# A change to a kernel

A Trainium2 kernel in raw Bass for eight cores. Each change is traced through the code before it is run; then its result is given, and at the end why.

## The inputs

From the reference program:

~~~python
kernel_name = 'mk_seq_preln_d1_jaxref_1024_8365d5'
def setup_inputs(seed: int = 0):
    np.random.seed(seed)
    _w = jnp.asarray
    def _L0_attn_setup():
        import jax, jax.numpy as jnp
        import numpy as np
        HEADS = 16
        DIMS = [64, 64, 64, 64]
        EPS = 0.0001
        P_POW = 2
        def _cdist(Q, K):
            q2 = jnp.sum(Q * Q, axis=-1)
            k2 = jnp.sum(K * K, axis=-1)
            qk = jnp.einsum('hbtd,hbsd->hbts', Q, K)
            d2 = q2[..., :, None] + k2[..., None, :] - 2.0 * qk
            return jnp.sqrt(jnp.maximum(d2, 0.0))
        key = jax.random.key(seed)
        ks = jax.random.split(key, 4)
        b, t, d_in = (2, 2048, 1024)
        d_proj = HEADS * sum(DIMS)
        X = jax.random.normal(ks[0], (b, t, d_in), dtype=jnp.float32)
        W_in = jax.random.normal(ks[1], (d_in, d_proj), dtype=jnp.float32) * d_in ** (-0.5)
        b_in = jnp.zeros((d_proj,), dtype=jnp.float32)
        W_out = jax.random.normal(ks[2], (HEADS * DIMS[2], d_in), dtype=jnp.float32) * (HEADS * DIMS[2]) ** (-0.5)
        b_out = jnp.zeros((d_in,), dtype=jnp.float32)
        return {'X': X, 'W_in': W_in, 'b_in': b_in, 'W_out': W_out, 'b_out': b_out}
    _L0_attn_in = _L0_attn_setup()
    def _L0_ffn_setup():
        import jax, jax.numpy as jnp
        import numpy as np
        key = jax.random.key(seed)
        kx, kw = jax.random.split(key)
        x = jax.random.normal(kx, (32, 4096, 1024), dtype=jnp.float32)
        weight = jax.random.normal(kw, (1024, 1024), dtype=jnp.float32) * 0.01
        return {'x': x, 'weight': weight}
    _L0_ffn_in = _L0_ffn_setup()
    _d = {
        "L0_attn_X": _L0_attn_in["X"],
        "L0_attn_W_in": _L0_attn_in["W_in"],
        "L0_attn_b_in": _L0_attn_in["b_in"],
        "L0_attn_W_out": _L0_attn_in["W_out"],
        "L0_attn_b_out": _L0_attn_in["b_out"],
        "L0_ffn_weight": _L0_ffn_in["weight"],
    }
    _x0 = _d["L0_attn_X"]
    _d["L0_attn_X"] = jax.random.normal(jax.random.fold_in(jax.random.key(seed), 1), (4, 4096, 1024), dtype=_x0.dtype)
    del _x0
    return _d
~~~

## The kernel

This version passes the check below.

~~~python
import contextlib
import numpy as np
import concourse.bass as bass
import concourse.mybir as mybir
from concourse.bass_utils import run_bass_kernel_spmd
from concourse.alu_op_type import AluOpType as ALU
AF = mybir.ActivationFunctionType
F32 = mybir.dt.float32
BF16 = mybir.dt.bfloat16
B, T, D = 4, 4096, 1024
HEADS = 16
TOWN = 2048
SLEN = 4096
NPAIR = HEADS // 2
NCH = D // 128
NT = SLEN // 128
NTO = TOWN // 128
EPS = 1e-4
LNEPS = 1e-5
NU = HEADS * 64
UPP = 128
NACC = HEADS * 4
GPP = 24
YB = 5
LAG = 7
SQD = 2
B0 = 3
DRAIN = 48
VROW = NT * 192
def unit(u):
    h = u // 64
    return h, (u // 16) % 4, u % 16
def build_nc():
    nc = bass.Bass("TRN2", target_bir_lowering=False)
    x_h = nc.dram_tensor("x", [SLEN, D], F32, kind="ExternalInput").ap()
    wkq_h = nc.dram_tensor("w_kq", [NPAIR, 128, NCH * 256], F32, kind="ExternalInput").ap()
    wvg_h = nc.dram_tensor("w_vg", [NPAIR, 128, NCH * 256], F32, kind="ExternalInput").ap()
    bias_h = nc.dram_tensor("b_kqvg", [128, 4 * NPAIR], F32, kind="ExternalInput").ap()
    wout_h = nc.dram_tensor("w_out", [128, NCH * D], F32, kind="ExternalInput").ap()
    bout_h = nc.dram_tensor("b_out", [128, D], F32, kind="ExternalInput").ap()
    wffn_h = nc.dram_tensor("w_ffn", [128, NCH * D], F32, kind="ExternalInput").ap()
    identb_h = nc.dram_tensor("identb", [128, 128], BF16, kind="ExternalInput").ap()
    cst_h = nc.dram_tensor("cst", [128, 4], F32, kind="ExternalInput").ap()
    esum_h = nc.dram_tensor("esum", [128, 36], F32, kind="ExternalInput").ap()
    y_h = nc.dram_tensor("y", [TOWN, D], F32, kind="ExternalOutput").ap()
    base = nc.sbuf_base
    top = [((base + 63) // 64) * 64]
    def at(name, shape, dtype, offset):
        return nc.alloc_sbuf_tensor_at(name, shape, dtype, offset=offset)
    def place(nbytes):
        o = top[0]
        top[0] += nbytes
        return o
    o_xnt = place(65536)
    o_st = place(12288)
    o_w = place(8192)
    o_v = [place(2 * VROW), place(2 * VROW)]
    o_k = [place(8192), place(8192)]
    o_q = [place(4096), place(4096)]
    o_h = place(28672)
    o_yr = place(YB * 8192)
    o_sq = place(4096)
    o_se = place(2048)
    o_vt = place(1024)
    o_bias = place(128)
    o_bq2 = place(32)
    o_ident = place(256)
    o_cst = place(32)
    o_esum = place(160)
    o_lns = place(128)
    XnT = at("XnT", [128, NCH * SLEN], BF16, o_xnt)
    st = at("st", [128, SLEN + TOWN], BF16, o_st)
    Wkq = at("Wkq", [128, NCH * 256], BF16, o_w)
    Wvg = at("Wvg", [128, NCH * 256], BF16, o_w + 4096)
    Vs = [at(f"Vs{i}", [128, VROW], BF16, o_v[i]) for i in range(2)]
    Kh = [at(f"Kh{i}", [68, SLEN], BF16, o_k[i]) for i in range(2)]
    Qh = [at(f"Qh{i}", [68, TOWN], BF16, o_q[i]) for i in range(2)]
    Hp = [at(f"Hp{i}", [128, TOWN], BF16, o_h + 4096 * i) for i in range(NPAIR - 1)]
    Hp.append(at("Hp7", [128, TOWN], BF16, o_xnt + 61440))
    yr = at("yr", [128, YB * 2048], F32, o_yr)
    wr = [at(f"wr{i}", [128, 1024], BF16, o_yr + 4096 * i) for i in range(2 * YB)]
    sq = at("sq", [128, 1024], F32, o_sq)
    hl = at("hl", [24, 1024], BF16, o_sq)
    sE = at("sE", [128, 512], F32, o_se)
    vt = at("vt", [128, 512], BF16, o_vt)
    bias = at("bias", [128, 4 * NPAIR], F32, o_bias)
    bq2 = at("bq2", [128, 1], F32, o_bq2)
    ident = at("ident", [128, 128], BF16, o_ident)
    cst = at("cst", [128, 4], F32, o_cst)
    esum = at("esum", [128, 36], F32, o_esum)
    nc.const_aps.register(F32, EPS, cst[:, 0:1])
    nc.const_aps.register(F32, LNEPS, cst[:, 1:2])
    nc.const_aps.register(F32, EPS * EPS, cst[:, 2:3])
    xst = [at(f"xst{i}", [128, D], F32, o_yr + 4096 * i) for i in range(4)]
    xn = [at(f"xn{i}", [128, D], BF16, o_yr + 16384 + 2048 * i) for i in range(2)]
    bns = [at(f"bns{i}", [128, 12], F32, o_yr + 20480 + 64 * i) for i in range(2)]
    mv = [at(f"mv{i}", [128, 2], F32, o_lns + 32 * i) for i in range(2)]
    rs = [at(f"rs{i}", [128, 1], F32, o_lns + 64 + 32 * i) for i in range(2)]
    woutb = at("woutb", [128, NCH * D], BF16, o_xnt)
    wffn = at("wffn", [128, NCH * D], F32, o_xnt + 16384)
    sgn = at("sgn", [128, NCH * D], BF16, o_yr + 16384)
    xt = [at(f"xt{i}", [128, D], F32, o_st + 4096 * i) for i in range(NTO)]
    boutb = at("boutb", [128, D], F32, o_yr + 12288)
    xn2 = [at(f"xn2{i}", [128, D], BF16, o_yr + 2048 * i) for i in range(2)]
    xn2T = [at(f"xn2T{i}", [128, D], BF16, o_yr + 4096 + 2048 * i) for i in range(2)]
    bns2 = [at(f"bns2{i}", [128, 12], F32, o_yr + 8192 + 64 * i) for i in range(2)]
    es = contextlib.ExitStack()
    pS = [es.enter_context(nc.psum_tensor(f"pS{i}", [128, 1024], F32)) for i in range(2)]
    pA = [es.enter_context(nc.psum_tensor(f"pA{i}", [128, 512], F32)) for i in range(2)]
    pp = es.enter_context(nc.psum_tensor("pp", [128, 1024], F32))
    ppb = [pp[:, 0:512], pp[:, 512:1024]]
    pT0 = [pS[0][:, 0:512].bitcast(BF16), pS[0][:, 512:1024].bitcast(BF16)]
    pT1 = [pA[0][:].bitcast(BF16), pA[1][:].bitcast(BF16)]
    def sem(name):
        return es.enter_context(nc.semaphore(name))
    s_cst = sem("cst_loaded")
    s_xld = [sem(f"x_loaded{i}") for i in range(4)]
    s_ms = sem("ones_set")
    s_bn = sem("bn")
    s_rstd = sem("rstd")
    s_xn = sem("xn")
    s_pt = sem("pt")
    s_xnt = sem("xnt")
    s_wkq = sem("wkq_loaded")
    s_wvg = sem("wvg_loaded")
    s_pp = sem("proj_done")
    s_e0 = sem("first_pair_evac")
    s_v0 = sem("first_pair_v")
    s_ppf = sem("proj_evac")
    s_vt = sem("v_transposed")
    s_v = sem("v_ready")
    s_kc = sem("k_copied")
    s_bq = sem("bq2")
    s_ksq = sem("k_squared")
    s_ksum = sem("k_summed")
    s_hl = sem("hl")
    s_kq = [sem("kq0"), sem("kq1")]
    s_S = sem("scores")
    s_p1 = sem("p1")
    s_p2 = sem("p2")
    s_p3 = sem("p3")
    s_sq = sem("squares")
    s_av = sem("av")
    s_se = sem("rowinv")
    s_n = sem("normalised")
    s_h = sem("h_done")
    s_wo = sem("wout_loaded")
    s_wf = sem("wffn_loaded")
    s_bo = sem("bout_loaded")
    s_xt = [sem(f"xt_loaded{i}") for i in range(NTO)]
    s_xb = sem("xb")
    s_sg = sem("sgn")
    s_o = sem("outproj")
    s_x1 = sem("x1")
    s_bn2 = sem("bn2")
    s_rstd2 = sem("rstd2")
    s_xn2 = sem("xn2")
    s_pt2 = sem("pt2")
    s_x2t = sem("x2t")
    s_f = sem("ffn")
    s_y = sem("y_done")
    s_out = sem("stored")
    def pro_group(t):
        n, i = t // 4 - 1, t % 4
        if n < 0 or n > 7:
            return None
        if n < 4:
            return "KVQG"[i], n
        return ("KV"[i], n) if i < 2 else None
    PRO = [pro_group(t) for t in range(NT + 5)]
    PRO_IDX = {}
    for g in PRO:
        if g is not None:
            PRO_IDX[g] = len(PRO_IDX)
    PRO_ORDER = [g for g in PRO if g is not None]
    PRO_V = [g for g in PRO if g is not None and g[0] == "V"]
    PRO_SUMS = [g for g in PRO if g is not None and g[0] in "KQ"]
    def row_of(kind, n):
        return n if kind == "K" else 8 + n
    def group_of(gi):
        if gi < 8:
            return "K", gi
        if gi < 12:
            return "Q", gi - 8
        if gi < 20:
            return "V", gi - 12
        return "G", gi - 20
    def sync_prog(sync):
        sync.dma_start(out=cst[:], in_=cst_h).then_inc(s_cst, 16)
        sync.dma_start(out=ident[:], in_=identb_h).then_inc(s_cst, 16)
        for t in range(NT):
            if t >= 4:
                sync.wait_ge(s_xn, t - 3)
            sync.dma_start(out=xst[t % 4][:], in_=x_h[t * 128:(t + 1) * 128, :]).then_inc(s_xld[t % 4], 16)
            if t == 3:
                sync.dma_start(out=bias[:], in_=bias_h).then_inc(s_cst, 16)
                sync.dma_start(out=esum[:], in_=esum_h).then_inc(s_cst, 16)
        for q in range(NPAIR):
            for hp in range(2):
                a0 = 64 * hp
                if q >= 1:
                    sync.wait_ge(s_ppf, GPP * (q - 1) + 12)
                    sync.wait_ge(s_S, UPP * (q - 1) + 64 * (hp + 1))
                else:
                    sync.wait_ge(s_e0, GPP)
                    sync.wait_ge(s_ms, 6)
                sync.dma_start(out=Kh[hp][0:64, :], in_=st[a0:a0 + 64, 0:SLEN]).then_inc(s_kq[hp], 16)
                sync.dma_start(out=Qh[hp][0:64, :], in_=st[a0:a0 + 64, SLEN:SLEN + TOWN]).then_inc(s_kq[hp], 16)
                sync.wait_ge(s_hl, 2 * q + 2)
                for part in range(2):
                    c0 = part * 512
                    sync.dma_start(out=Kh[hp][64 + part:65 + part, :].rearrange("o (g n) -> o g n", n=512),
                                   in_=hl[12 * hp:12 * hp + 8, c0:c0 + 512]).then_inc(s_kq[hp], 16)
                    sync.dma_start(out=Qh[hp][66 + part:67 + part, :].rearrange("o (g n) -> o g n", n=512),
                                   in_=hl[12 * hp + 8:12 * hp + 12, c0:c0 + 512]).then_inc(s_kq[hp], 16)
        sync.wait_ge(s_ppf, GPP * (NPAIR - 1))
        sync.dma_start(out=wffn[:], in_=wffn_h).then_inc(s_wf, 16)
        sync.wait_ge(s_kq[0], 96 * NPAIR)
        sync.wait_ge(s_kq[1], 96 * NPAIR)
        for t in range(7):
            if t == 5:
                sync.wait_ge(s_av, UPP * (NPAIR - 1))
            sync.dma_start(out=xt[t][:], in_=x_h[t * 128:(t + 1) * 128, :]).then_inc(s_xt[t], 16)
        sync.wait_ge(s_S, NU)
        sync.wait_ge(s_av, NU)
        sync.dma_start(out=boutb[:], in_=bout_h).then_inc(s_bo, 16)
        for t in range(7, NTO):
            sync.dma_start(out=xt[t][:], in_=x_h[t * 128:(t + 1) * 128, :]).then_inc(s_xt[t], 16)
        for t in range(NTO):
            sync.wait_ge(s_y, 2 * t + 2)
            sync.dma_start(out=y_h[t * 128:(t + 1) * 128, :], in_=xt[t][:]).then_inc(s_out, 16)
        sync.wait_ge(s_out, 16 * NTO)
    def tensor_prog(tensor):
        def project(kind, n, dst, c):
            w = Wkq if kind in "KQ" else Wvg
            j0 = c * 256 + (0 if kind in "KV" else 128)
            return tensor.matmul(dst, w[:, j0:j0 + 128], XnT[:, c * SLEN + n * 512:c * SLEN + (n + 1) * 512],
                                 start=(c == 0), stop=(c == NCH - 1))
        def turn_v(dst):
            for k in range(4):
                i = tensor.transpose(dst.bitcast(BF16)[:, k * 128:(k + 1) * 128],
                                     vt[:, k * 128:(k + 1) * 128], ident[:])
            i.then_inc(s_vt, 1)
        def rowsum(dst, m, row):
            tensor.matmul(dst[0:24, :], esum[:, 11 - row:35 - row], sq[:, (m % 2) * 512:(m % 2) * 512 + 512],
                          start=(m == 0), stop=(m == 11)).then_inc(s_ksum, 1)
        tensor.wait_ge(s_cst, 64)
        for t in range(NT + 3):
            if t < NT:
                tensor.wait_ge(s_xn, t + 1)
                if t >= 2:
                    tensor.wait_ge(s_xnt, t - 1)
                for c in range(NCH):
                    i = tensor.transpose(pT0[t % 2][:, c * 128:(c + 1) * 128],
                                         xn[t % 2][:, c * 128:(c + 1) * 128], ident[:])
                i.then_inc(s_pt, 1)
            if PRO[t] is not None:
                kind, n = PRO[t]
                k = PRO_IDX[PRO[t]]
                tensor.wait_ge(s_wkq, 16)
                tensor.wait_ge(s_wvg, 16)
                tensor.wait_ge(s_xnt, 4 * n + 4)
                if k >= 2:
                    tensor.wait_ge(s_e0, k - 1)
                if k >= 2 and PRO_ORDER[k - 2] in PRO_V:
                    tensor.wait_ge(s_v0, PRO_V.index(PRO_ORDER[k - 2]) + 1)
                for c in range(NCH):
                    i = project(kind, n, ppb[k % 2], c)
                i.then_inc(s_pp, 1)
            if t >= 1 and PRO[t - 1] in PRO_V:
                k = PRO_IDX[PRO[t - 1]]
                tensor.wait_ge(s_e0, k + 1)
                turn_v(ppb[k % 2])
            if t >= 4 and PRO[t - 4] in PRO_SUMS:
                m = PRO_SUMS.index(PRO[t - 4])
                tensor.wait_ge(s_ksq, m + 1)
                rowsum(pA[0], m, row_of(*PRO[t - 4]))
        tensor.wait_ge(s_ksq, 12)
        rowsum(pA[0], 11, row_of(*PRO_SUMS[11]))
        def scores(u):
            h, qc, g = unit(u)
            hp = h % 2
            if u % 64 == 0:
                tensor.wait_ge(s_kq[hp], 96 * (h // 2 + 1))
            if u >= 2:
                tensor.wait_ge(s_p2, u - 1)
            else:
                tensor.wait_ge(s_xnt, NT)
            for k in range(2):
                s = 2 * g + k
                i = tensor.matmul(pS[u % 2][:, k * 512:(k + 1) * 512],
                                  Kh[hp][:, s * 128:(s + 1) * 128],
                                  Qh[hp][:, qc * 512:(qc + 1) * 512], start=True, stop=True)
            i.then_inc(s_S, 1)
        def splice(q, j):
            g0 = GPP * (q - 1)
            if 0 <= j < 48:
                gi, quarter = j // 4, j % 4
                kind, n = group_of(gi)
                if quarter == 0:
                    if gi == 0:
                        tensor.wait_ge(s_wkq, 16 * (q + 1))
                        tensor.wait_ge(s_hl, 2 * q)
                    if q >= 2 or gi >= 2:
                        tensor.wait_ge(s_ppf, g0 + max(0, gi - 1))
                    else:
                        tensor.wait_ge(s_v0, 8)
                for c in range(2 * quarter, 2 * quarter + 2):
                    i = project(kind, n, ppb[gi % 2], c)
                if quarter == 3:
                    i.then_inc(s_pp, 1)
            if 49 <= j < 73 and j % 2 == 1:
                m = (j - 49) // 2
                if m == 0:
                    tensor.wait_ge(s_ppf, g0 + 12)
                else:
                    tensor.wait_ge(s_ksq, 12 * q + m)
                tensor.matmul(ppb[1], ident[:], st[:, m * 512:(m + 1) * 512],
                              start=True, stop=True).then_inc(s_kc, 1)
            if 52 <= j < 76 and j % 2 == 0:
                m = (j - 52) // 2
                tensor.wait_ge(s_ksq, 12 * q + m + 1)
                rowsum(ppb[0], m, m)
            if 76 <= j < 124:
                gi, quarter = 12 + (j - 76) // 4, j % 4
                kind, n = group_of(gi)
                bank = ppb[(gi + 1) % 2]
                if quarter == 0:
                    if gi == 12:
                        tensor.wait_ge(s_wvg, 16 * (q + 1))
                        tensor.wait_ge(s_ksq, 12 * q + 12)
                    elif gi == 13:
                        tensor.wait_ge(s_hl, 2 * q + 2)
                    elif gi < 22:
                        tensor.wait_ge(s_v, 8 * (q - 1) + gi - 13)
                    else:
                        tensor.wait_ge(s_ppf, g0 + gi - 1)
                for c in range(2 * quarter, 2 * quarter + 2):
                    i = project(kind, n, bank, c)
                if quarter == 3:
                    i.then_inc(s_pp, 1)
            if 81 <= j <= 109 and (j - 81) % 4 == 0:
                n = (j - 81) // 4
                tensor.wait_ge(s_ppf, g0 + 13 + n)
                turn_v(ppb[(n + 1) % 2])
        def weighted_v(u):
            h, qc, g = unit(u)
            hp, n = h % 2, u // 16
            tensor.wait_ge(s_sq, u + 1)
            if u == 0:
                tensor.wait_ge(s_v0, 8)
            elif u % UPP == 0:
                tensor.wait_ge(s_v, 8 * (h // 2))
            if g == 0 and n >= 2:
                tensor.wait_ge(s_h, n - 1)
            if u == 0:
                tensor.wait_ge(s_hl, 2)
                tensor.wait_ge(s_ms, 6)
            v = Vs[(h // 2) % 2]
            for k in range(2):
                s = 2 * g + k
                i = tensor.matmul(pA[n % 2][:], v[:, s * 192 + 64 * hp:s * 192 + 64 * hp + 128],
                                  wr[u % (2 * YB)][:, k * 512:(k + 1) * 512],
                                  start=(s == 0), stop=(s == NT - 1))
            i.then_inc(s_av, 1)
        for u in range(NU + LAG):
            if u < NU:
                scores(u)
                if u // UPP + 1 < NPAIR:
                    splice(u // UPP + 1, u % UPP - B0)
            if u >= LAG:
                weighted_v(u - LAG)
        def out_proj(t):
            if t == 0:
                tensor.wait_ge(s_wo, 16)
                tensor.wait_ge(s_h, NACC)
                tensor.wait_ge(s_p2, NU)
            if t >= 2:
                tensor.wait_ge(s_x1, t - 1)
            for half in range(2):
                for p in range(NPAIR):
                    i = tensor.matmul(pS[t % 2][:, half * 512:(half + 1) * 512],
                                      Hp[p][:, t * 128:(t + 1) * 128],
                                      woutb[:, p * D + half * 512:p * D + (half + 1) * 512],
                                      start=(p == 0), stop=(p == NPAIR - 1))
            i.then_inc(s_o, 1)
        def transpose_x(t):
            tensor.wait_ge(s_xn2, t + 1)
            if t >= 2:
                tensor.wait_ge(s_x2t, t - 1)
            for c in range(NCH):
                i = tensor.transpose(pT1[t % 2][:, c * 128:(c + 1) * 128],
                                     xn2[t % 2][:, c * 128:(c + 1) * 128], ident[:])
            i.then_inc(s_pt2, 1)
        def ffn(t):
            tensor.wait_ge(s_x2t, t + 1)
            if t == 0:
                tensor.wait_ge(s_sg, NCH)
            for half in range(2):
                if t >= 1:
                    tensor.wait_ge(s_y, 2 * t - 1 + half)
                for c in range(NCH):
                    i = tensor.matmul(ppb[half], xn2T[t % 2][:, c * 128:(c + 1) * 128],
                                      sgn[:, c * D + half * 512:c * D + (half + 1) * 512],
                                      start=(c == 0), stop=(c == NCH - 1))
                i.then_inc(s_f, 1)
        out_proj(0)
        out_proj(1)
        for t in range(NTO):
            transpose_x(t)
            if t + 2 < NTO:
                out_proj(t + 2)
            ffn(t)
    def vector_prog(vector):
        def norm(t):
            vector.wait_ge(s_rstd, t + 1)
            vector.wait_ge(s_bn, 3 * t + 3)
            if t >= 2:
                vector.wait_ge(s_pt, t - 1)
            vector.tensor_scalar(out=xn[t % 2][:], in0=xst[t % 4][:], scalar1=mv[t % 2][:, 0:1],
                                 scalar2=rs[t % 2][:], op0=ALU.subtract, op1=ALU.mult).then_inc(s_xn, 1)
        def evac(q, gi, src):
            kind, n = group_of(gi)
            b0 = 4 * q + "KQVG".index(kind)
            dst = {"K": st[:, n * 512:(n + 1) * 512], "Q": st[:, SLEN + (n % 4) * 512:SLEN + (n % 4 + 1) * 512],
                   "V": vt[:], "G": Hp[q][:, (n % 4) * 512:(n % 4 + 1) * 512]}[kind]
            vector.wait_ge(s_pp, GPP * q + gi + 1)
            if kind == "Q":
                vector.tensor_scalar(out=dst, in0=src, scalar1=bias[:, b0:b0 + 1], scalar2=-2.0,
                                     op0=ALU.add, op1=ALU.mult).then_inc(s_ppf, 1)
            else:
                vector.tensor_scalar(out=dst, in0=src, scalar1=bias[:, b0:b0 + 1], scalar2=None,
                                     op0=ALU.add).then_inc(s_ppf, 1)
        def place_v(q, n, src):
            vector.wait_ge(s_vt, 8 * q + n + 1)
            vector.tensor_copy(
                out=Vs[q % 2][:, n * 768:(n + 1) * 768].rearrange("p (t k e) -> p t k e", k=3, e=64)[:, :, 0:3:2, :],
                in_=src.bitcast(BF16)[:, 0:512].rearrange("p (t k e) -> p t k e", k=2, e=64)).then_inc(s_v, 1)
        def k_square(q, m):
            vector.wait_ge(s_kc, 12 * (q - 1) + m + 1)
            if m == 0:
                vector.wait_ge(s_kq[0], 96 * q)
                vector.wait_ge(s_kq[1], 96 * q)
            elif m >= 2:
                vector.wait_ge(s_ksum, 12 * q + m - 1)
            vector.tensor_tensor(out=sq[:, (m % 2) * 512:(m % 2) * 512 + 512], in0=ppb[1],
                                 in1=st[:, m * 512:(m + 1) * 512], op=ALU.mult).then_inc(s_ksq, 1)
        def hi_lo(q, src):
            vector.wait_ge(s_ksum, 12 * (q + 1))
            if q >= 1:
                vector.wait_ge(s_kq[0], 96 * q)
                vector.wait_ge(s_kq[1], 96 * q)
            vector.tensor_scalar(out=hl[:, 0:512], in0=src[0:24, :], scalar1=cst[0:24, 3:4], scalar2=None,
                                 op0=ALU.mult).then_inc(s_hl, 1)
            vector.wait_ge(s_hl, 2 * q + 1)
            vector.scalar_tensor_tensor(out=hl[:, 512:1024], in0=src[0:24, :], scalar=cst[0:24, 3:4],
                                        in1=hl[:, 0:512], op0=ALU.mult, op1=ALU.subtract).then_inc(s_hl, 1)
        for i in range(2):
            vector.memset(Vs[i][:].rearrange("p (t c) -> p t c", c=192)[:, :, 64:128], 1.0).then_inc(s_ms, 1)
            vector.memset(Kh[i][64:68, :], 1.0).then_inc(s_ms, 1)
            vector.memset(Qh[i][64:68, :], 1.0).then_inc(s_ms, 1)
        for t in range(NT + 1):
            if t < NT:
                vector.wait_ge(s_xld[t % 4], 16 * (t // 4 + 1))
                for half in range(2):
                    vector.bn_stats(out=bns[t % 2][:, 6 * half:6 * half + 6],
                                    in_=xst[t % 4][:, 512 * half:512 * (half + 1)]).then_inc(s_bn, 1)
                vector.wait_ge(s_bn, 3 * t + 2)
                vector.bn_aggr(out=mv[t % 2][:], in_=bns[t % 2][:]).then_inc(s_bn, 1)
            if 1 <= t <= NT:
                norm(t - 1)
            if t == 3:
                vector.wait_ge(s_cst, 64)
                vector.tensor_scalar(out=bq2[:], in0=bias[:, 1:2], scalar1=-2.0, scalar2=None,
                                     op0=ALU.mult).then_inc(s_bq, 1)
        hi_lo(0, pA[0])
        def second(u):
            vector.wait_ge(s_p1, u + 1)
            o = (u % (2 * YB)) * 1024
            vector.scalar_tensor_tensor(out=yr[:, o:o + 1024], in0=yr[:, o:o + 1024], scalar=0.5 / EPS,
                                        in1=pS[u % 2][:], op0=ALU.add, op1=ALU.mult).then_inc(s_p2, 1)
        def splice(q, j):
            if 4 <= j <= 48 and j % 4 == 0:
                gi = j // 4 - 1
                if gi == 0:
                    vector.wait_ge(s_kq[0], 96 * q)
                    vector.wait_ge(s_kq[1], 96 * q)
                evac(q, gi, ppb[gi % 2])
            if 50 <= j < 74 and j % 2 == 0:
                k_square(q, (j - 50) // 2)
            if j == 75:
                hi_lo(q, ppb[0])
            if 80 <= j <= 124 and j % 4 == 0:
                gi = 12 + (j - 80) // 4
                if 12 < gi < 20:
                    vector.wait_ge(s_vt, 8 * q + gi - 12)
                evac(q, gi, ppb[(gi + 1) % 2])
            if 82 <= j <= 110 and (j - 82) % 4 == 0:
                n = (j - 82) // 4
                if n == 0:
                    vector.wait_ge(s_av, UPP * (q - 1))
                place_v(q, n, ppb[(n + 1) % 2])
        def normalise(n, step):
            h, qc = n // 4, n % 4
            a0 = 64 * (h % 2)
            acc = pA[n % 2][a0:a0 + 64, :]
            if step == 0:
                vector.wait_ge(s_se, n + 1)
                vector.tensor_tensor(out=acc, in0=acc, in1=sE[a0:a0 + 64, :], op=ALU.mult).then_inc(s_n, 1)
            elif step == 1:
                vector.wait_ge(s_n, 2 * n + 1)
                vector.tensor_tensor(out=acc, in0=acc, in1=sE[a0:a0 + 64, :], op=ALU.mult).then_inc(s_n, 1)
            else:
                gated = Hp[h // 2][a0:a0 + 64, qc * 512:(qc + 1) * 512]
                vector.wait_ge(s_n, 2 * n + 2)
                vector.wait_ge(s_e0, GPP) if h < 2 else vector.wait_ge(s_ppf, GPP * (h // 2))
                vector.tensor_tensor(out=gated, in0=acc, in1=gated, op=ALU.mult).then_inc(s_h, 1)
        for u in range(NU + DRAIN):
            if u < NU:
                second(u)
            if u < NU - UPP:
                splice(u // UPP + 1, u % UPP - B0)
            k = u - 18 - LAG
            if k >= 0 and k % 16 < 3 and k // 16 < NACC:
                normalise(k // 16, k % 16)
        def stats(t):
            vector.wait_ge(s_o, t + 1)
            vector.wait_ge(s_xb, t + 1)
            vector.tensor_tensor(out=xt[t][:], in0=pS[t % 2][:], in1=xt[t][:], op=ALU.add).then_inc(s_x1, 1)
            vector.wait_ge(s_x1, t + 1)
            for half in range(2):
                vector.bn_stats(out=bns2[t % 2][:, 6 * half:6 * half + 6],
                                in_=xt[t][:, 512 * half:512 * (half + 1)]).then_inc(s_bn2, 1)
            vector.wait_ge(s_bn2, 3 * t + 2)
            vector.bn_aggr(out=mv[t % 2][:], in_=bns2[t % 2][:]).then_inc(s_bn2, 1)
            vector.wait_ge(s_bn2, 3 * t + 3)
            vector.wait_ge(s_rstd2, t + 1)
            if t >= 2:
                vector.wait_ge(s_pt2, t - 1)
            vector.tensor_scalar(out=xn2[t % 2][:], in0=xt[t][:], scalar1=mv[t % 2][:, 0:1],
                                 scalar2=rs[t % 2][:], op0=ALU.subtract, op1=ALU.mult).then_inc(s_xn2, 1)
        def finish_tile(t):
            for half in range(2):
                vector.wait_ge(s_f, 2 * t + half + 1)
                vector.tensor_tensor(out=xt[t][:, half * 512:(half + 1) * 512], in0=ppb[half],
                                     in1=xt[t][:, half * 512:(half + 1) * 512], op=ALU.add).then_inc(s_y, 1)
        stats(0)
        for t in range(1, NTO):
            stats(t)
            finish_tile(t - 1)
        finish_tile(NTO - 1)
    def scalar_prog(scalar):
        scalar.preload_act_table(AF.Abs_reciprocal_sqrt)
        scalar.wait_ge(s_cst, 64)
        def evac(g):
            kind, n = g
            k = PRO_IDX[g]
            src = ppb[k % 2]
            scalar.wait_ge(s_pp, k + 1)
            if kind == "K":
                scalar.activation(out=st[:, n * 512:(n + 1) * 512], in_=src, func=AF.Identity,
                                  bias=bias[:, 0:1]).then_inc(s_e0, 1)
            elif kind == "Q":
                scalar.wait_ge(s_bq, 1)
                scalar.activation(out=st[:, SLEN + n * 512:SLEN + (n + 1) * 512], in_=src, func=AF.Identity,
                                  bias=bq2[:], scale=-2.0).then_inc(s_e0, 1)
            elif kind == "G":
                scalar.activation(out=Hp[0][:, n * 512:(n + 1) * 512], in_=src, func=AF.Identity,
                                  bias=bias[:, 3:4]).then_inc(s_e0, 1)
            else:
                if n >= 1:
                    scalar.wait_ge(s_vt, n)
                scalar.activation(out=vt[:], in_=src, func=AF.Identity, bias=bias[:, 2:3]).then_inc(s_e0, 1)
        def place_v(g):
            n = g[1]
            scalar.wait_ge(s_vt, n + 1)
            scalar.activation(
                out=Vs[0][:, n * 768:(n + 1) * 768].rearrange("p (t k e) -> p t k e", k=3, e=64)[:, :, 0:3:2, :],
                in_=ppb[PRO_IDX[g] % 2].bitcast(BF16)[:, 0:512].rearrange("p (t k e) -> p t k e", k=2, e=64),
                func=AF.Copy).then_inc(s_v0, 1)
        for t in range(NT + 5):
            if t < NT:
                scalar.wait_ge(s_bn, 3 * t + 3)
                if t >= 2:
                    scalar.wait_ge(s_xn, t - 1)
                scalar.activation(out=rs[t % 2][:], in_=mv[t % 2][:, 1:2], func=AF.Abs_reciprocal_sqrt,
                                  bias=LNEPS).then_inc(s_rstd, 1)
            if 2 <= t < NT + 2:
                k = t - 2
                scalar.wait_ge(s_pt, k + 1)
                scalar.activation(out=XnT[:].rearrange("p (c s) -> p c s", s=SLEN)[:, :, k * 128:(k + 1) * 128],
                                  in_=pT0[k % 2].rearrange("p (c s) -> p c s", s=128),
                                  func=AF.Copy).then_inc(s_xnt, 1)
            if 2 <= t < NT + 4 and PRO[t - 2] is not None:
                evac(PRO[t - 2])
            if t >= 3 and PRO[t - 3] in PRO_V:
                place_v(PRO[t - 3])
        def first(u):
            scalar.wait_ge(s_S, u + 1)
            if u >= 2 * YB:
                scalar.wait_ge(s_av, u - 2 * YB + 1)
            else:
                scalar.wait_ge(s_xn, NT)
                scalar.wait_ge(s_pt, NT)
            o = (u % (2 * YB)) * 1024
            scalar.activation(out=yr[:, o:o + 1024], in_=pS[u % 2][:],
                              func=AF.Abs_reciprocal_sqrt).then_inc(s_p1, 1)
        def third(u):
            scalar.wait_ge(s_p2, u + 1)
            o = (u % (2 * YB)) * 1024
            scalar.activation(out=yr[:, o:o + 1024], in_=yr[:, o:o + 1024], func=AF.Abs_reciprocal_sqrt,
                              bias=EPS * EPS, scale=2.0 * EPS).then_inc(s_p3, 1)
        def row_inverse(n):
            hp = (n // 4) % 2
            a0, r0 = 64 * hp, 64 * (1 - hp)
            prev = n - 1 if n % 4 else n - 5
            scalar.wait_ge(s_av, 16 * n + 16)
            if prev >= 0:
                scalar.wait_ge(s_n, 2 * prev + 2)
            scalar.activation(out=sE[a0:a0 + 64, :], in_=pA[n % 2][r0:r0 + 64, :], func=AF.Abs_reciprocal_sqrt,
                              bias=EPS).then_inc(s_se, 1)
        for u in range(NU + DRAIN):
            if u < NU:
                first(u)
            if 1 <= u <= NU:
                third(u - 1)
            if u >= 16 + LAG and (u - 16 - LAG) % 16 == 0 and (u - 16 - LAG) // 16 < NACC:
                row_inverse((u - 16 - LAG) // 16)
        scalar.wait_ge(s_wf, 16)
        scalar.wait_ge(s_av, NU)
        for c in range(NCH):
            scalar.activation(out=sgn[:, c * D:(c + 1) * D], in_=wffn[:, c * D:(c + 1) * D],
                              func=AF.Sign).then_inc(s_sg, 1)
        for t in range(NTO):
            scalar.wait_ge(s_bn2, 3 * t + 3)
            if t >= 2:
                scalar.wait_ge(s_xn2, t - 1)
            scalar.activation(out=rs[t % 2][:], in_=mv[t % 2][:, 1:2], func=AF.Abs_reciprocal_sqrt,
                              bias=LNEPS).then_inc(s_rstd2, 1)
            scalar.wait_ge(s_pt2, t + 1)
            if t >= 2:
                scalar.wait_ge(s_f, 2 * t - 2)
            scalar.activation(out=xn2T[t % 2][:], in_=pT1[t % 2], func=AF.Copy).then_inc(s_x2t, 1)
    def gpsimd_prog(gpsimd):
        gpsimd.dma_start(out=Wkq[:], in_=wkq_h[0]).then_inc(s_wkq, 16)
        gpsimd.dma_start(out=Wvg[:], in_=wvg_h[0]).then_inc(s_wvg, 16)
        for m, g in enumerate(PRO_SUMS):
            c0 = (0 if g[0] == "K" else SLEN) + g[1] * 512
            gpsimd.wait_ge(s_e0, PRO_IDX[g] + 1)
            if m >= 2:
                gpsimd.wait_ge(s_ksum, m - 1)
            gpsimd.tensor_tensor(out=sq[:, (m % 2) * 512:(m % 2) * 512 + 512], in0=st[:, c0:c0 + 512],
                                 in1=st[:, c0:c0 + 512], op=ALU.mult).then_inc(s_ksq, 1)
        gpsimd.wait_ge(s_e0, GPP)
        gpsimd.dma_start(out=Wkq[:], in_=wkq_h[1]).then_inc(s_wkq, 16)
        gpsimd.dma_start(out=Wvg[:], in_=wvg_h[1]).then_inc(s_wvg, 16)
        def square(u):
            gpsimd.wait_ge(s_p3, u + 1)
            o = (u % (2 * YB)) * 1024
            gpsimd.tensor_tensor(out=wr[u % (2 * YB)][:], in0=yr[:, o:o + 1024], in1=yr[:, o:o + 1024],
                                 op=ALU.mult).then_inc(s_sq, 1)
        for u in range(NU + DRAIN):
            if SQD <= u < NU + SQD:
                square(u - SQD)
            if u < NU - UPP:
                q, j = u // UPP + 1, u % UPP - B0
                if j == 52 and q + 1 < NPAIR:
                    gpsimd.wait_ge(s_ppf, GPP * (q - 1) + 12)
                    gpsimd.dma_start(out=Wkq[:], in_=wkq_h[q + 1]).then_inc(s_wkq, 16)
            if UPP <= u < NU and u % UPP == 2:
                q = u // UPP
                gpsimd.wait_ge(s_ppf, GPP * q)
                if q + 1 < NPAIR:
                    gpsimd.dma_start(out=Wvg[:], in_=wvg_h[q + 1]).then_inc(s_wvg, 16)
                else:
                    gpsimd.dma_start(out=woutb[:], in_=wout_h).then_inc(s_wo, 16)
        gpsimd.wait_ge(s_bo, 16)
        for t in range(NTO):
            gpsimd.wait_ge(s_xt[t], 16)
            gpsimd.tensor_tensor(out=xt[t][:], in0=xt[t][:], in1=boutb[:], op=ALU.add).then_inc(s_xb, 1)
    with es:
        with nc.Block() as block:
            block.sync(sync_prog)
            block.tensor(tensor_prog)
            block.vector(vector_prog)
            block.scalar(scalar_prog)
            block.gpsimd(gpsimd_prog)
    return nc
_NC_CACHE = None
def kernel(L0_attn_X, L0_attn_W_in, L0_attn_b_in, L0_attn_W_out, L0_attn_b_out, L0_ffn_weight):
    global _NC_CACHE
    X = np.asarray(L0_attn_X, dtype=np.float32)
    W_in = np.asarray(L0_attn_W_in, dtype=np.float32)
    b_in = np.asarray(L0_attn_b_in, dtype=np.float32)
    W_out = np.asarray(L0_attn_W_out, dtype=np.float32)
    b_out = np.asarray(L0_attn_b_out, dtype=np.float32)
    W_ffn = np.asarray(L0_ffn_weight, dtype=np.float32)
    import ml_dtypes
    wp = W_in.reshape(NCH, 128, NPAIR, 2, 4, 64).transpose(2, 1, 0, 4, 3, 5)
    wkq = np.ascontiguousarray(wp[:, :, :, [1, 0]]).reshape(NPAIR, 128, NCH * 256)
    wvg = np.ascontiguousarray(wp[:, :, :, [2, 3]]).reshape(NPAIR, 128, NCH * 256)
    bp = b_in.reshape(NPAIR, 2, 4, 64)
    bkqvg = np.ascontiguousarray(bp[:, :, [1, 0, 2, 3], :].transpose(1, 3, 0, 2)).reshape(128, 4 * NPAIR)
    wout = np.ascontiguousarray(W_out.reshape(NCH, 128, D).transpose(1, 0, 2)).reshape(128, NCH * D)
    wffn = np.ascontiguousarray(W_ffn.T.reshape(NCH, 128, D).transpose(1, 0, 2)).reshape(128, NCH * D)
    boutb = np.ascontiguousarray(np.broadcast_to(b_out.reshape(1, D), (128, D)))
    identb = np.eye(128, dtype=np.float32).astype(ml_dtypes.bfloat16)
    cstv = np.zeros((128, 4), dtype=np.float32)
    cstv[:, 0] = EPS
    cstv[:, 1] = LNEPS
    cstv[:, 2] = EPS * EPS
    guard = 1.0 + 2.0 ** -16
    for hp in range(2):
        cstv[12 * hp:12 * hp + 8, 3] = guard
        cstv[12 * hp + 8:12 * hp + 12, 3] = 0.25 * guard
    esum = np.zeros((128, 36), dtype=np.float32)
    esum[0:64, 11] = 1.0
    esum[64:128, 23] = 1.0
    if _NC_CACHE is None:
        _NC_CACHE = build_nc()
    nc = _NC_CACHE
    in_maps = []
    for c in range(8):
        b, half = c // 2, c % 2
        xb = X[b] if half == 0 else np.roll(X[b], -TOWN, axis=0)
        in_maps.append({
            "x": np.ascontiguousarray(xb), "w_kq": wkq, "w_vg": wvg, "b_kqvg": bkqvg, "w_out": wout,
            "b_out": boutb, "w_ffn": wffn, "identb": identb, "cst": cstv, "esum": esum,
        })
    res = run_bass_kernel_spmd(nc, in_maps, core_ids=list(range(8)))
    out = np.empty((B, T, D), dtype=np.float32)
    for c in range(8):
        b, half = c // 2, c % 2
        out[b, half * TOWN:(half + 1) * TOWN, :] = res.results[c]["y"]
    return out
~~~

## The check

Each version is built for the chip and then run in the instruction-level simulator with its race detector on. The run must end, and the outputs must be finite and agree with the reference within bounds. A version can fail by a data race, a semaphore race, a deadlock, NaN or inf, wrong values, a read of memory that it has not written, or a refusal by the build. The simulator fills memory that was never written with NaN and refuses most reads of bytes that still belong to an earlier tile. The race detector takes semaphore waits and drains, with what follows from them, as order. Queue order serves between TensorE's matmuls and transposes, except in the row-tile case below; on another engine it does not order a compute instruction's write after an earlier compute instruction's read, whatever the distance. It also counts as data races, when nothing orders them, two engines on one PSUM bank and 32-partition quadrant, reads included; two matmuls from different row tiles of one tiling mode into one bank and quadrant; and two Pool instructions in which different Q7 cores both read or both write the same 16 partitions, the cores being counted from each operand's start partition. A wait on an engine's compute instruction covers its earlier compute instructions. Most reads of SBUF or PSUM bytes last written under another tensor's name are refused, padding included.

## Change 1, to the kernel above

~~~diff
--- before.py
+++ after.py
@@ -129,7 +129,6 @@
     s_ppf = sem("proj_evac")
     s_vt = sem("v_transposed")
     s_v = sem("v_ready")
-    s_kc = sem("k_copied")
     s_bq = sem("bq2")
     s_ksq = sem("k_squared")
     s_ksum = sem("k_summed")
@@ -182,9 +181,20 @@
             return "K", gi
         if gi < 12:
             return "Q", gi - 8
-        if gi < 20:
-            return "V", gi - 12
-        return "G", gi - 20
+        if gi < 16:
+            return "G", gi - 12
+        return "V", gi - 16
+    def first_slot(gi):
+        if gi < 12:
+            return 4 * gi
+        if gi < 16:
+            return 51 + 6 * (gi - 12)
+        return 75 if gi == 16 else 85 + 5 * (gi - 17)
+    def bank_of(gi):
+        if gi < 12:
+            return gi % 2
+        return 1 if gi < 17 else gi % 2
+    START = {first_slot(gi): gi for gi in range(GPP)}
     def sync_prog(sync):
         sync.dma_start(out=cst[:], in_=cst_h).then_inc(s_cst, 16)
         sync.dma_start(out=ident[:], in_=identb_h).then_inc(s_cst, 16)
@@ -292,57 +302,53 @@
                                   Kh[hp][:, s * 128:(s + 1) * 128],
                                   Qh[hp][:, qc * 512:(qc + 1) * 512], start=True, stop=True)
             i.then_inc(s_S, 1)
+        def group_start(q, gi):
+            done = GPP * (q - 1)
+            if gi == 0:
+                tensor.wait_ge(s_wkq, 16 * (q + 1))
+                tensor.wait_ge(s_hl, 2 * q)
+            if gi < 2:
+                if q >= 2:
+                    tensor.wait_ge(s_v, 8 * (q - 1))
+                else:
+                    tensor.wait_ge(s_v0, 8)
+            elif gi < 12:
+                tensor.wait_ge(s_ppf, done + gi - 1)
+            elif gi < 17:
+                tensor.wait_ge(s_wvg, 16 * (q + 1))
+                tensor.wait_ge(s_ppf, done + gi)
+            elif gi == 17:
+                tensor.wait_ge(s_v, 8 * (q - 1) + 1)
+            elif gi == 18:
+                tensor.wait_ge(s_hl, 2 * q + 2)
+            else:
+                tensor.wait_ge(s_v, 8 * (q - 1) + gi - 17)
+        def group_part(gi, part, parts):
+            kind, n = group_of(gi)
+            c0, c1 = (NCH * part + parts - 1) // parts, (NCH * (part + 1) + parts - 1) // parts
+            for c in range(c0, c1):
+                i = project(kind, n, ppb[bank_of(gi)], c)
+            if part == parts - 1:
+                i.then_inc(s_pp, 1)
         def splice(q, j):
-            g0 = GPP * (q - 1)
-            if 0 <= j < 48:
-                gi, quarter = j // 4, j % 4
-                kind, n = group_of(gi)
-                if quarter == 0:
-                    if gi == 0:
-                        tensor.wait_ge(s_wkq, 16 * (q + 1))
-                        tensor.wait_ge(s_hl, 2 * q)
-                    if q >= 2 or gi >= 2:
-                        tensor.wait_ge(s_ppf, g0 + max(0, gi - 1))
-                    else:
-                        tensor.wait_ge(s_v0, 8)
-                for c in range(2 * quarter, 2 * quarter + 2):
-                    i = project(kind, n, ppb[gi % 2], c)
-                if quarter == 3:
-                    i.then_inc(s_pp, 1)
-            if 49 <= j < 73 and j % 2 == 1:
-                m = (j - 49) // 2
+            for back in range(4):
+                gi = START.get(j - back)
+                if gi is not None:
+                    parts = 4 if gi < 12 else 3
+                    if back == 0:
+                        group_start(q, gi)
+                    if back < parts:
+                        group_part(gi, back, parts)
+            if 48 <= j < 84 and j % 6 < 2:
+                m = 2 * ((j - 48) // 6) + j % 6
                 if m == 0:
-                    tensor.wait_ge(s_ppf, g0 + 12)
-                else:
-                    tensor.wait_ge(s_ksq, 12 * q + m)
-                tensor.matmul(ppb[1], ident[:], st[:, m * 512:(m + 1) * 512],
-                              start=True, stop=True).then_inc(s_kc, 1)
-            if 52 <= j < 76 and j % 2 == 0:
-                m = (j - 52) // 2
-                tensor.wait_ge(s_ksq, 12 * q + m + 1)
+                    tensor.wait_ge(s_ppf, GPP * (q - 1) + 11)
+                tensor.wait_ge(s_ksq, 12 + 6 * (q - 1) + m // 2 + 1)
                 rowsum(ppb[0], m, m)
-            if 76 <= j < 124:
-                gi, quarter = 12 + (j - 76) // 4, j % 4
-                kind, n = group_of(gi)
-                bank = ppb[(gi + 1) % 2]
-                if quarter == 0:
-                    if gi == 12:
-                        tensor.wait_ge(s_wvg, 16 * (q + 1))
-                        tensor.wait_ge(s_ksq, 12 * q + 12)
-                    elif gi == 13:
-                        tensor.wait_ge(s_hl, 2 * q + 2)
-                    elif gi < 22:
-                        tensor.wait_ge(s_v, 8 * (q - 1) + gi - 13)
-                    else:
-                        tensor.wait_ge(s_ppf, g0 + gi - 1)
-                for c in range(2 * quarter, 2 * quarter + 2):
-                    i = project(kind, n, bank, c)
-                if quarter == 3:
-                    i.then_inc(s_pp, 1)
-            if 81 <= j <= 109 and (j - 81) % 4 == 0:
-                n = (j - 81) // 4
-                tensor.wait_ge(s_ppf, g0 + 13 + n)
-                turn_v(ppb[(n + 1) % 2])
+            gi = START.get(j - 6)
+            if gi is not None and gi >= 16:
+                tensor.wait_ge(s_ppf, GPP * (q - 1) + gi + 1)
+                turn_v(ppb[bank_of(gi)])
         def weighted_v(u):
             h, qc, g = unit(u)
             hp, n = h % 2, u // 16
@@ -436,15 +442,6 @@
             vector.tensor_copy(
                 out=Vs[q % 2][:, n * 768:(n + 1) * 768].rearrange("p (t k e) -> p t k e", k=3, e=64)[:, :, 0:3:2, :],
                 in_=src.bitcast(BF16)[:, 0:512].rearrange("p (t k e) -> p t k e", k=2, e=64)).then_inc(s_v, 1)
-        def k_square(q, m):
-            vector.wait_ge(s_kc, 12 * (q - 1) + m + 1)
-            if m == 0:
-                vector.wait_ge(s_kq[0], 96 * q)
-                vector.wait_ge(s_kq[1], 96 * q)
-            elif m >= 2:
-                vector.wait_ge(s_ksum, 12 * q + m - 1)
-            vector.tensor_tensor(out=sq[:, (m % 2) * 512:(m % 2) * 512 + 512], in0=ppb[1],
-                                 in1=st[:, m * 512:(m + 1) * 512], op=ALU.mult).then_inc(s_ksq, 1)
         def hi_lo(q, src):
             vector.wait_ge(s_ksum, 12 * (q + 1))
             if q >= 1:
@@ -480,26 +477,24 @@
             vector.scalar_tensor_tensor(out=yr[:, o:o + 1024], in0=yr[:, o:o + 1024], scalar=0.5 / EPS,
                                         in1=pS[u % 2][:], op0=ALU.add, op1=ALU.mult).then_inc(s_p2, 1)
         def splice(q, j):
-            if 4 <= j <= 48 and j % 4 == 0:
-                gi = j // 4 - 1
+            gi = START.get(j - 4)
+            if gi is not None and gi < 12:
                 if gi == 0:
                     vector.wait_ge(s_kq[0], 96 * q)
                     vector.wait_ge(s_kq[1], 96 * q)
-                evac(q, gi, ppb[gi % 2])
-            if 50 <= j < 74 and j % 2 == 0:
-                k_square(q, (j - 50) // 2)
-            if j == 75:
+                evac(q, gi, ppb[bank_of(gi)])
+            gi = START.get(j - 3)
+            if gi is not None and gi >= 12:
+                if gi > 16:
+                    vector.wait_ge(s_vt, 8 * q + gi - 16)
+                evac(q, gi, ppb[bank_of(gi)])
+            gi = START.get(j - 7)
+            if gi is not None and gi >= 16:
+                if gi == 16:
+                    vector.wait_ge(s_av, UPP * (q - 1))
+                place_v(q, gi - 16, ppb[bank_of(gi)])
+            if j == 81:
                 hi_lo(q, ppb[0])
-            if 80 <= j <= 124 and j % 4 == 0:
-                gi = 12 + (j - 80) // 4
-                if 12 < gi < 20:
-                    vector.wait_ge(s_vt, 8 * q + gi - 12)
-                evac(q, gi, ppb[(gi + 1) % 2])
-            if 82 <= j <= 110 and (j - 82) % 4 == 0:
-                n = (j - 82) // 4
-                if n == 0:
-                    vector.wait_ge(s_av, UPP * (q - 1))
-                place_v(q, n, ppb[(n + 1) % 2])
         def normalise(n, step):
             h, qc = n // 4, n % 4
             a0 = 64 * (h % 2)
@@ -521,8 +516,8 @@
             if u < NU - UPP:
                 splice(u // UPP + 1, u % UPP - B0)
             k = u - 18 - LAG
-            if k >= 0 and k % 16 < 3 and k // 16 < NACC:
-                normalise(k // 16, k % 16)
+            if k >= 0 and k % 16 in (0, 4, 8) and k // 16 < NACC:
+                normalise(k // 16, (k % 16) // 4)
         def stats(t):
             vector.wait_ge(s_o, t + 1)
             vector.wait_ge(s_xb, t + 1)
@@ -605,6 +600,9 @@
             o = (u % (2 * YB)) * 1024
             scalar.activation(out=yr[:, o:o + 1024], in_=pS[u % 2][:],
                               func=AF.Abs_reciprocal_sqrt).then_inc(s_p1, 1)
+        def k_square(q, i):
+            scalar.wait_ge(s_ksum, 12 * q + 2 * i)
+            scalar.activation(out=sq[:], in_=st[:, i * 1024:(i + 1) * 1024], func=AF.Square).then_inc(s_ksq, 1)
         def third(u):
             scalar.wait_ge(s_p2, u + 1)
             o = (u % (2 * YB)) * 1024
@@ -624,6 +622,10 @@
                 first(u)
             if 1 <= u <= NU:
                 third(u - 1)
+            if u < NU - UPP:
+                j = u % UPP - B0
+                if 44 <= j < 80 and (j - 44) % 12 == 6:
+                    k_square(u // UPP + 1, (j - 44) // 6)
             if u >= 16 + LAG and (u - 16 - LAG) % 16 == 0 and (u - 16 - LAG) // 16 < NACC:
                 row_inverse((u - 16 - LAG) // 16)
         scalar.wait_ge(s_wf, 16)
@@ -654,6 +656,15 @@
         gpsimd.wait_ge(s_e0, GPP)
         gpsimd.dma_start(out=Wkq[:], in_=wkq_h[1]).then_inc(s_wkq, 16)
         gpsimd.dma_start(out=Wvg[:], in_=wvg_h[1]).then_inc(s_wvg, 16)
+        def k_square(q, i):
+            gpsimd.wait_ge(s_ppf, GPP * (q - 1) + 12)
+            if i == 0:
+                gpsimd.wait_ge(s_kq[0], 96 * q)
+                gpsimd.wait_ge(s_kq[1], 96 * q)
+            else:
+                gpsimd.wait_ge(s_ksum, 12 * q + 2 * i)
+            gpsimd.tensor_tensor(out=sq[:], in0=st[:, i * 1024:(i + 1) * 1024], in1=st[:, i * 1024:(i + 1) * 1024],
+                                 op=ALU.mult).then_inc(s_ksq, 1)
         def square(u):
             gpsimd.wait_ge(s_p3, u + 1)
             o = (u % (2 * YB)) * 1024
@@ -664,7 +675,9 @@
                 square(u - SQD)
             if u < NU - UPP:
                 q, j = u // UPP + 1, u % UPP - B0
-                if j == 52 and q + 1 < NPAIR:
+                if 44 <= j < 80 and (j - 44) % 12 == 0:
+                    k_square(q, (j - 44) // 6)
+                if j == 53 and q + 1 < NPAIR:
                     gpsimd.wait_ge(s_ppf, GPP * (q - 1) + 12)
                     gpsimd.dma_start(out=Wkq[:], in_=wkq_h[q + 1]).then_inc(s_wkq, 16)
             if UPP <= u < NU and u % UPP == 2:
~~~

### Trace

1. Hunks in order.
 - `s_kc` is deleted.
 - `group_of` swaps G (now gi 12..15) and V (now 16..23). `first_slot`, `bank_of` and `START` are new.
 - The tensor splice is rebuilt with `group_start` and `group_part`. Row sums move to j 48..79 and `turn_v` to start+6. It touches `ppb[0]`, `ppb[1]`, `s_pp`, `s_v`, `s_ppf`, `s_hl` and `s_ksum`.
 - The vector `k_square` is removed. Vector evac moves to start+4 or start+3, `place_v` to start+7, and `hi_lo` to j = 81.
 - `normalise` steps are spaced by 4.
 - Scalar and gpsimd gain `k_square`, each over 1024 columns of `st` into all of `sq`, with one `s_ksq` increment.
 - The Wkq reload moves to j = 53.

2. Do the slots and parts cover each group? Starts are 0,4,..,44, then 51, 57, 63, 69, 75, then 85, 90, .., 115, all distinct. With three parts, `c0` is 0, 3, 6 and the last end is 26//3 = 8. With four parts it is 0, 2, 4, 6, ending at 35//4 = 8. The last `place_v` falls at j = 122, and j reaches 124. Every chunk is issued once, so nothing is lost.

3. Can banks collide? Row sums sit in `ppb[0]` from j = 48. The first waits `s_ppf` at done+11, which is evac of gi 10, the last even K/Q group. gi 12..17 use bank 1. gi 12 waits done+12, so gi 11 is out; gi 16 waits done+16. gi 17 waits `s_v` 8(q-1)+1, the placement of V0 from bank 1. gi 18 takes bank 0 after `s_hl` 2q+2, when `hi_lo` has read it. gi 23 waits +6, the placement of gi 21. For the next pair gi 0 waits `s_v` 8(q-1), all eight placements. These are semaphore waits, so each bank hand-over is ordered.

4. Do two engines raising `s_ksq` make a race? For q = 1 Pool does i = 0, 2, 4 at j = 44, 56, 68 and Scalar i = 1, 3, 5 at j = 50, 62, 74. Instruction i = 1 waits `s_ksum` 12+2, that is row sum m = 1, which waited `s_ksq` 13 from Pool. i = 2 waits 16, from m = 3, which waited 14. Across pairs, Pool's i = 0 waits `s_kq` 96q, which follows `s_hl`, which follows all twelve row sums. The increments form one chain.

5. Who orders `sq`, `hl` and `st`? `hl` overlays `sq`; Pool i = 0 waits both `s_kq` at 96q, so the DMAs have read `hl`. It also waits `s_ppf` +12, so all 6144 columns of `st` are written; Scalar inherits this through `s_ksum`. Each later i waits for both row sums of its predecessor. i = 5 reads columns 5120..6143, inside `st`. `hi_lo` waits `s_ksum` 12(q+1), so overwriting `sq` is ordered, and vector evac gi 0 of the next pair comes after it. Operands are SBUF on Pool and on Scalar, legal for both. Whether Square shares the active table costs only a load.

6. Can Pool's early stop at j = 44 lock the machine? There u = 47 in the pair, and squares through 45 are out. It waits for evac gi 11 on vector at u = 51, which needs `scores(51)` and its `s_p1`. Tensor iteration 50 ends with `weighted_v(43)`, needing 44 squares, and 46 exist. `first(51)` needs `s_av` 42. Tensor's row sum at u = 51 comes after `scores(51)`. Pool is therefore released. Scalar at u = 53 waits row sum m = 1 of tensor iteration 52, which needs only `weighted_v(44)` before it. Pool i = 2 at u = 59 waits tensor 58, whose predecessors need sq 51 while 58 are out. No cycle appears.

7. Are counts for `vt` right? Evac gi 17 waits `s_vt` 8q+1, the turn of gi 16; `turn_v(gi)` waits `s_ppf` gi+1; `place_v` waits 8q+n+1. For gi 16 the wait on `s_pp` lies behind all earlier turns on the tensor queue. The `vt` reuse is covered.

8. The swap of G and V moves the write of `Hp[q]` ahead of the V projections. Does any `Hp` share bytes with an operand of V? `Hp.append(at("Hp7", [128, TOWN], BF16, o_xnt + 61440))` lies inside `XnT`, which spans 65536 bytes from `o_xnt`. Chunk c = 7 starts at 7*8192 = 57344, so byte 61440 is token (61440-57344)/2 = 2048 of chunk 7. Hp7 is exactly chunk 7, tokens 2048..4095, that is n = 4..7.

9. Follow q = 7. gi 12..15 are G with n = 0..3; evac writes `Hp[q][:, (n % 4) * 512:...]`, so G0 overwrites chunk 7 tokens 2048..2559, and so on to 4095. The vector engine does this at j = 54..72. Then V with n = 4 is gi 20, start 100; its third part has c = 6, 7, and `project` reads `XnT[:, c * SLEN + n * 512:...]`, columns 7*4096+2048 onward. Those bytes now hold gate values written as `Hp7`. In the old order gi 12..19 were V, so every V group preceded G; G itself reads only n = 0..3, which Hp7 does not cover.

10. Is this overwrite ordered? gi 16 waits `s_ppf` done+16, all four G evacuations, and gi 20 follows. The K reads of the same bytes (gi 4..7) precede evac gi 12 through `s_pp`. So it is not a race: the tensor engine surely reads `XnT` bytes last written under the name `Hp7`. The check refuses such a read before wrong values can be compared.

11. Remaining place: `normalise` ends at u = 16n+33, before `weighted_v` for n+2 at 16n+39; `row_inverse(n+1)` at 16n+39 needs step 1 from 16n+29. The last step is at u = 1041, below 1072. This holds.

12. Weighing: the synchronisation of the new schedule traces clean, while the overlay of Hp7 on the tail of XnT is broken on every schedule in the last pair, at V n = 4. Expected first failure: a refused read of bytes holding another tensor's data; wrong values would be the consequence if it were let through.

Verdict before the run: it reads memory that it has not written, or goes out of bounds (chance of passing: 3 in 100).

### Result

The version read memory that it had not written, or went out of bounds.

~~~text
RuntimeError: Attempt to read data for sbuf tensor XnT_43 (id: 6) accessed memory that's potentially conflicting with
  - Hp7_60 (line 49, 
~~~

## Trying a fix

Steps 8 to 10 found it: the refused tensor `XnT_43` is read by V n = 4 after the gates went in as `Hp7_60`; the message is cut after "line 49, ". `Hp7` needs 4096 bytes dead before G: `Wkq` fits, once `xt[3]` leaves them for the `XnT` tail.

~~~diff
--- before.py
+++ after.py
@@ -77,5 +77,5 @@
     Qh = [at(f"Qh{i}", [68, TOWN], BF16, o_q[i]) for i in range(2)]
     Hp = [at(f"Hp{i}", [128, TOWN], BF16, o_h + 4096 * i) for i in range(NPAIR - 1)]
-    Hp.append(at("Hp7", [128, TOWN], BF16, o_xnt + 61440))
+    Hp.append(at("Hp7", [128, TOWN], BF16, o_w))
     yr = at("yr", [128, YB * 2048], F32, o_yr)
     wr = [at(f"wr{i}", [128, 1024], BF16, o_yr + 4096 * i) for i in range(2 * YB)]
@@ -100,5 +100,5 @@
     wffn = at("wffn", [128, NCH * D], F32, o_xnt + 16384)
     sgn = at("sgn", [128, NCH * D], BF16, o_yr + 16384)
-    xt = [at(f"xt{i}", [128, D], F32, o_st + 4096 * i) for i in range(NTO)]
+    xt = [at(f"xt{i}", [128, D], F32, o_xnt + 61440 if i == 3 else o_st + 4096 * i) for i in range(NTO)]
     boutb = at("boutb", [128, D], F32, o_yr + 12288)
     xn2 = [at(f"xn2{i}", [128, D], BF16, o_yr + 2048 * i) for i in range(2)]
~~~

G0's evacuation waits `s_pp` behind every K and Q matmul of pair 7, and `Wkq` is not reloaded then, so `Hp7` is free to land there. `xt[3]` loads after `s_ppf` reaches 168, when all V projections are done, and lies past `wffn`, which ends at byte 49152. No space is added. The remaining risk is a fault in the last pair or the tail that the refusal hid; the counts there trace clean. Chance of passing: 90 in 100.

The patched version passed the check.

The pass confirms that the refusal is gone and that behind it, in pair 7 or the tail, there was no other fault that the check finds; the patched version was not run on a chip. The patch cures the fault by moving bytes: it adds no wait and keeps the new schedule whole. The two hunks were run only together. By the code the second is needed, since `xt[3]` would otherwise be loaded over `Hp7` before `out_proj` reads it.

## Why change 1 failed

The deciding rule is the check's: most reads of SBUF or PSUM bytes last written under another tensor's name are refused, and this matmul's read of `XnT` is one of them. It meets the overlay of Hp7 on the tail of `XnT`, which no wait can make safe while G comes before V.

The old order protected these lines: V was gi 12..19, so the last tokens of `XnT` were read before G, which reads only n = 0..3, overwrote them.

A chip would be harmed as well (not run): by the code, V of pair 7 for tokens 2048..4095 would be projected with gate values in place of chunk 7 of `XnT`, one of its eight chunks.

The trace in hindsight. Steps 8 to 10 decided it, and they hold: the overlay arithmetic, the swap of G before V, and the wait of gi 16 on `s_ppf` done+16, which fixes the write before the read. Recounted: slots 51, 57, 63, 69, 75, 85 to 115; `place_v` ending at j = 122; `normalise` ending at 16*63+33 = 1041, below 1072; the V parts cut at 0, 3, 6, 8.

The patched version keeps the new schedule and differs only in two placements, so the ordering traced in steps 3 to 7 and 11 passes the check. Step 5 left the activation table for Square open, as a cost only; no run here timed it.

To carry over. When a change reorders groups in a kernel with hand-placed buffers, compute which bytes each moved write covers and list every later read of them, the last trip included, where one buffer may be placed differently.
